# Sharing the count-limit check of the head sub-windows between ScalarE and VectorE, with the matching loop and semaphore changes on three engines

A Trainium2 kernel in raw Bass, reviewed for correctness before it was run.

## The reference

~~~python
import numpy as np
import jax
import jax.numpy as jnp
def _softmax(x, axis=-1):
    return jax.nn.softmax(x, axis=axis)
def _gelu(x):
    return jax.nn.gelu(x, approximate=True)
def _silu(x):
    return jax.nn.silu(x)
def _sigmoid(x):
    return jax.nn.sigmoid(x)
def _layernorm(x, axis=-1, eps=1e-05):
    m = jnp.mean(x, axis=axis, keepdims=True)
    v = jnp.var(x, axis=axis, keepdims=True)
    return (x - m) / jnp.sqrt(v + eps)
def _scatter_add(tgt, idx, src, axis=0):
    return tgt.at[idx].add(src)
def _segment_sum(src, seg, n):
    return jax.ops.segment_sum(src, seg, n)
kernel_name = 'mk_gnn_preln_d2_gnn_r8_1e7563'
def setup_inputs(seed: int=0):
    np.random.seed(seed)
    _w = jnp.asarray
    def _rec_inputs():
        import jax
        import jax.numpy as jnp
        _gk = jax.random.key(seed)
        x = -0.000202 + 1 * jax.random.normal(jax.random.fold_in(_gk, 1), (12500, 64), jnp.float32)
        src = jax.random.randint(jax.random.fold_in(_gk, 2), (200000,), 0, 12500, jnp.int32)
        dst = jnp.minimum((12500 * jax.random.uniform(jax.random.fold_in(_gk, 3), (200000,)) ** 2.0).astype(jnp.int32), 99999)
        _o = jnp.argsort(dst, stable=True)
        src = src[_o]
        dst = dst[_o]
        edge_attr_50 = jax.random.uniform(jax.random.fold_in(_gk, 12), (200000, 50), jnp.float32, 0.0, 1)
        return (x, src, dst, edge_attr_50)
    x, src, dst, edge_attr_50 = _rec_inputs()
    def _L0_gnn_setup():
        import jax, jax.numpy as jnp
        import numpy as np
        N = 12500
        E = 200000
        D_IN, D_H, D_OUT = (64, 64, 64)
        def _gcn_conv(x, W, b, src, dst, norm):
            h = x @ W
            msg = h[src] * norm[:, None]
            out = jax.ops.segment_sum(msg, dst, num_segments=N)
            return out + b
        key = jax.random.key(seed)
        ks = jax.random.split(key, 8)
        node_embed = jax.random.normal(ks[0], (N, D_IN), dtype=jnp.float32)
        message_edge = jax.random.randint(ks[1], (2, E), 0, N, dtype=jnp.int32)
        s = 0.05
        W1 = jax.random.normal(ks[2], (D_IN, D_H), dtype=jnp.float32) * s
        b1 = jnp.zeros((D_H,), dtype=jnp.float32)
        W2 = jax.random.normal(ks[3], (D_H, D_H), dtype=jnp.float32) * s
        b2 = jnp.zeros((D_H,), dtype=jnp.float32)
        W3 = jax.random.normal(ks[4], (D_H, D_OUT), dtype=jnp.float32) * s
        b3 = jnp.zeros((D_OUT,), dtype=jnp.float32)
        return {'node_embed': node_embed, 'message_edge': message_edge, 'W1': W1, 'b1': b1, 'W2': W2, 'b2': b2, 'W3': W3, 'b3': b3}
    _L0_gnn_all = _L0_gnn_setup()
    _L0_gnn_in = {k: v for k, v in _L0_gnn_all.items() if k in ('W1', 'b1', 'W2', 'b2', 'W3', 'b3')}
    del _L0_gnn_all
    def _L1_gnn_setup():
        import jax, jax.numpy as jnp
        import numpy as np
        N_NODES = 12500
        N_EDGES = 200000
        D_IN = 64
        D_RADIAL = 50
        D_HIDDEN = 64
        D_OUT = 64
        key = jax.random.key(seed)
        ks = jax.random.split(key, 10)
        x = jax.random.normal(ks[0], (N_NODES, D_IN), dtype=jnp.float32)
        edge_basis = jax.random.uniform(ks[1], (N_EDGES, D_RADIAL), dtype=jnp.float32)
        src = jax.random.randint(ks[2], (N_EDGES,), 0, N_NODES, dtype=jnp.int32)
        dst = jax.random.randint(ks[3], (N_EDGES,), 0, N_NODES, dtype=jnp.int32)
        def lin(k, fan_in, fan_out):
            k1, k2 = jax.random.split(k)
            bound = 1.0 / np.sqrt(fan_in)
            W = jax.random.uniform(k1, (fan_out, fan_in), minval=-bound, maxval=bound, dtype=jnp.float32)
            b = jax.random.uniform(k2, (fan_out,), minval=-bound, maxval=bound, dtype=jnp.float32)
            return (W, b)
        W_pre, b_pre = lin(ks[4], D_IN, D_HIDDEN)
        W_rad, b_rad = lin(ks[5], D_RADIAL, D_HIDDEN)
        W_post, b_post = lin(ks[6], D_HIDDEN, D_OUT)
        return {'x': x, 'edge_basis': edge_basis, 'src': src, 'dst': dst, 'W_pre': W_pre, 'b_pre': b_pre, 'W_rad': W_rad, 'b_rad': b_rad, 'W_post': W_post, 'b_post': b_post}
    _L1_gnn_all = _L1_gnn_setup()
    _L1_gnn_in = {k: v for k, v in _L1_gnn_all.items() if k in ('W_pre', 'b_pre', 'W_rad', 'b_rad', 'W_post', 'b_post')}
    del _L1_gnn_all
    return {'x': x, 'src': src, 'dst': dst, 'edge_attr_50': edge_attr_50, 'L0_gnn_W1': _L0_gnn_in['W1'], 'L0_gnn_b1': _L0_gnn_in['b1'], 'L0_gnn_W2': _L0_gnn_in['W2'], 'L0_gnn_b2': _L0_gnn_in['b2'], 'L0_gnn_W3': _L0_gnn_in['W3'], 'L0_gnn_b3': _L0_gnn_in['b3'], 'L1_gnn_W_pre': _L1_gnn_in['W_pre'], 'L1_gnn_b_pre': _L1_gnn_in['b_pre'], 'L1_gnn_W_rad': _L1_gnn_in['W_rad'], 'L1_gnn_b_rad': _L1_gnn_in['b_rad'], 'L1_gnn_W_post': _L1_gnn_in['W_post'], 'L1_gnn_b_post': _L1_gnn_in['b_post']}
def reference(x, src, dst, edge_attr_50, L0_gnn_W1, L0_gnn_b1, L0_gnn_W2, L0_gnn_b2, L0_gnn_W3, L0_gnn_b3, L1_gnn_W_pre, L1_gnn_b_pre, L1_gnn_W_rad, L1_gnn_b_rad, L1_gnn_W_post, L1_gnn_b_post):
    import jax
    import jax.numpy as jnp
    def _L0_gnn_ref(node_embed, message_edge, W1, b1, W2, b2, W3, b3):
        import jax, jax.numpy as jnp
        import numpy as np
        N = 12500
        E = 200000
        D_IN, D_H, D_OUT = (64, 64, 64)
        def _gcn_conv(x, W, b, src, dst, norm):
            h = x @ W
            msg = h[src] * norm[:, None]
            out = jax.ops.segment_sum(msg, dst, num_segments=N)
            return out + b
        loop = jnp.arange(N, dtype=message_edge.dtype)
        src = jnp.concatenate([message_edge[0], loop])
        dst = jnp.concatenate([message_edge[1], loop])
        deg = jax.ops.segment_sum(jnp.ones_like(dst, dtype=jnp.float32), dst, num_segments=N)
        dinv = jnp.where(deg > 0, jax.lax.rsqrt(deg), 0.0)
        norm = dinv[src] * dinv[dst]
        x = jax.nn.relu(_gcn_conv(node_embed, W1, b1, src, dst, norm))
        x = jax.nn.relu(_gcn_conv(x, W2, b2, src, dst, norm))
        return _gcn_conv(x, W3, b3, src, dst, norm)
    def _L1_gnn_ref(x, edge_basis, src, dst, W_pre, b_pre, W_rad, b_rad, W_post, b_post):
        import jax, jax.numpy as jnp
        import numpy as np
        N_NODES = 12500
        N_EDGES = 200000
        D_IN = 64
        D_RADIAL = 50
        D_HIDDEN = 64
        D_OUT = 64
        hv = x @ W_pre.T + b_pre
        filt = edge_basis @ W_rad.T + b_rad
        msg = hv[src] * filt
        h = jax.ops.segment_sum(msg, dst, num_segments=N_NODES)
        return jax.nn.silu(h @ W_post.T + b_post)
    edge_index = jnp.stack([src, dst])
    h = jnp.maximum(_layernorm(x, axis=-1), 0.0)
    x = x + _L0_gnn_ref(h, edge_index, L0_gnn_W1, L0_gnn_b1, L0_gnn_W2, L0_gnn_b2, L0_gnn_W3, L0_gnn_b3)
    h = jnp.maximum(_layernorm(x, axis=-1), 0.0)
    x = x + _L1_gnn_ref(h, edge_attr_50, src, dst, L1_gnn_W_pre, L1_gnn_b_pre, L1_gnn_W_rad, L1_gnn_b_rad, L1_gnn_W_post, L1_gnn_b_post)
    return x
_drawn_inputs = setup_inputs
def setup_inputs(seed=0):
    import zlib
    import numpy as np
    out = dict(_drawn_inputs(seed))
    spreads = {'L0_gnn_b1': (0.0, 0.8), 'L0_gnn_b2': (0.0, 0.298), 'L0_gnn_b3': (0.0, 0.1)}
    factors = {'L0_gnn_W1': 3.163, 'L0_gnn_W2': 3.169}
    for name, (base, spread) in spreads.items():
        noise = np.random.default_rng([zlib.crc32(name.encode()), seed]).standard_normal(out[name].shape)
        drawn = base * np.exp(spread * noise) if base else spread * noise
        out[name] = jnp.asarray(drawn.astype(out[name].dtype))
    for name, factor in factors.items():
        out[name] = (out[name] * factor).astype(out[name].dtype)
    return out
~~~

## The kernel before

This version passed the check below.

Parts that the change does not touch are left out, as marked.

~~~python
from contextlib import ExitStack
import concourse.bass as bass
import numpy as np
from concourse import mybir
F32 = mybir.dt.float32
BF16 = mybir.dt.bfloat16
F16 = mybir.dt.float16
F8 = mybir.dt.float8e4
I32 = mybir.dt.int32
ALU = mybir.AluOpType
ACT = mybir.ActivationFunctionType
AX = mybir.AxisListType
REDUCE = bass.bass_isa.ReduceOp
P = 128
NODES, EDGES, D, RADIAL = 12500, 200000, 64, 50
WINDOWS = -(-NODES // P)
LAST = NODES - (WINDOWS - 1) * P
PAD_NODES = WINDOWS * P
SPAN = 160
MORE = 128
SUMS = PAD_NODES + SPAN
BLOCK_TILES = 8
BLOCK = BLOCK_TILES * P
BLOCKS = -(-EDGES // BLOCK)
TILES = BLOCKS * BLOCK_TILES
SLOTS = 4
ROUNDS = BLOCKS // SLOTS
ROUND_TILES = SLOTS * BLOCK_TILES
GATHERED = 16 * BLOCK_TILES
GROUP = 7
GROUPS = WINDOWS // GROUP
HEAD = 38
PAIRS = HEAD // 2
SUB = 16
SUBS = HEAD * P // SUB
JOINT = SUB * WINDOWS
MAIN = 3
EXTRA = 2
COUNT_MAX = 16
GCN_LAYERS = 3
PASSES = GCN_LAYERS + 1
EPS = 1e-5
assert BLOCKS % SLOTS == 0 and WINDOWS % GROUP == 0 and GROUPS % 2 == 0 and HEAD % 2 == 0
def PROJECT(p):
    return 2 * p
def COLLECT(p):
    return 2 * p + 1
POST = 2 * GCN_LAYERS + 1
def gnn_program(nc, x, src, dst, radial, W1, b1, W2, b2, W3, b3, W_pre, b_pre, W_rad, b_rad, W_post, b_post, out):
    ctx = ExitStack()
    with ctx:
        def sbuf(name, shape, dt=F32):
            return ctx.enter_context(nc.sbuf_tensor(name, shape, dt))
        def sem(name):
            return ctx.enter_context(nc.semaphore(name))
        def cut(buffer, at, n):
            return buffer[:, at:at + n]
        table = nc.dram_tensor("table", (PAD_NODES, D), F32, kind="Internal").ap()
        table_pw = table.rearrange("(p w) f -> p w f", w=WINDOWS)
        counts = nc.dram_tensor("counts", (HEAD, P, WINDOWS * P // 4), F32, kind="Internal").ap()
        row_i = sbuf("row_i", [P, TILES], I32)
        dst_rel = sbuf("dst_rel", [P, TILES])
        row_stage = sbuf("row_stage", [P, ROUND_TILES], I32)
        node = sbuf("node", [P, WINDOWS, D])
        joint_flat = node[:, :, :].rearrange("p w f -> p (w f)").bitcast(F16)
        joint_main = [[joint_flat[:, k * JOINT:(k + 1) * JOINT] for k in range(a * MAIN, (a + 1) * MAIN)]
# ... lines 67 to 69 left out
        xs = cut(wide, 0, WINDOWS * D).rearrange("p (w f) -> p w f", f=D)
        src_rem = cut(wide, WINDOWS * D, TILES // 2).bitcast(F16)
        joint_of = cut(wide, WINDOWS * D + TILES, TILES)
        parts = wide[:, :].bitcast(BF16).rearrange("p (w n) -> p w n", n=3 * D)
        ring = sbuf("ring", [P, 4 * TILES])
        src_i = cut(ring, 0, TILES).bitcast(I32)
        dst_i = cut(ring, TILES, TILES).bitcast(I32)
        dst_rem = cut(ring, 2 * TILES, TILES // 2).bitcast(BF16)
        dst_win = cut(ring, 3 * TILES, TILES // 2).bitcast(BF16)
        count_bytes = ring[:, :].rearrange("p (h n) -> p h n", h=2)
        count_ring = ring[:, :].bitcast(F8).rearrange("p (h q n) -> p h q n", h=2, n=P)
# ... lines 81 to 88 left out
        src_main = [cut(hot, a * MAIN * P // 2, MAIN * P // 2).bitcast(F16).rearrange("p (n k) -> p n k", n=P)
                    for a in range(2)]
        src_extra = [cut(hot, MAIN * P + a * EXTRA * P // 2, EXTRA * P // 2).bitcast(F16).rearrange("p (n k) -> p n k", n=P)
                     for a in range(2)]
        unused = [cut(hot, (MAIN + EXTRA) * P + a * JOINT // 2, JOINT // 2).bitcast(BF16) for a in range(2)]
        stage_nf = cut(hot, 0, 2 * GROUP * D).rearrange("p (h w f) -> p h w f", h=2, f=D)
        onehot_more = sbuf("onehot_more", [P, BLOCK_TILES, MORE])
# ... lines 96 to 102 left out
        iota_joint = cut(rows_flat, 0, JOINT // 2).bitcast(F16)
        sub_start = cut(rows_flat, JOINT // 2, SUBS)
        msg_flat = sbuf("msg_flat", [P, 2 * BLOCK_TILES * D])
        msg = msg_flat[:, :].rearrange("p (a n) -> p a n", a=2)
# ... lines 107 to 111 left out
        range_p1 = cut(msg_flat, 2 * BLOCKS, 2 * BLOCKS)
        joint_extra = [[joint_flat[:, k * JOINT:(k + 1) * JOINT] for k in range(2 * MAIN, 2 * MAIN + EXTRA)],
                       [cut(msg_flat, 0, JOINT // 2).bitcast(F16),
                        cut(rows_flat, JOINT // 2 + SUBS, JOINT // 2).bitcast(F16)]]
        stage_fn = sbuf("stage_fn", [P, 2, GROUP * P])
        sub_count = stage_fn[0:1, 0, 0:SUBS]
        sub_end = stage_fn[0:1, 0, SUBS:2 * SUBS]
        sub_tmp = stage_fn[0:1, 1, 0:SUBS]
        sub_i = stage_fn[0:1, 1, SUBS:2 * SUBS].bitcast(I32)
        tmp = sbuf("tmp", [P, GROUP, D])
        iota_i = tmp[:, :, :].rearrange("p w f -> p (w f)").bitcast(I32)
# ... lines 123 to 134 left out
        more = sbuf("more", [1, BLOCKS], I32)
        sub_tile = sbuf("sub_tile", [1, SUBS], I32)
        sub_more = sbuf("sub_more", [1, SUBS], I32)
        found = sbuf("found", [P, SUBS])
        found_ring = sbuf("found_ring", [P, 2, P // SUB])
        excess = sbuf("excess", [P, SUBS])
        check_p = sbuf("check_p", [P, 3])
        check = sbuf("check", [P, 3])
# ... lines 143 to 158 left out
        B_PRE, B_POST = 3, 4
        ps = ctx.enter_context(nc.psum_tensor("ps", [P, 8, 512], F32))
# ... lines 161 to 167 left out
        ps_sub = ps[0:1, 4, 0:P // SUB * HEAD]
        ps_count = [ps[:, 4 * a:4 * a + 4, 0:JOINT // 4] for a in range(2)]
        loaded = sem("loaded")
        xs_cleared = sem("xs_cleared")
        xs_loaded = sem("xs_loaded")
        radial_ones = sem("radial_ones")
        radial_loaded = [sem(f"radial_loaded{j}") for j in range(SLOTS)]
        gathered = [sem(f"gathered{j}") for j in range(SLOTS)]
        gather_turn = sem("gather_turn")
        sp_turn = sem("sp_turn")
        pe_turn = sem("pe_turn")
        act_turn = sem("act_turn")
        dve_turn = sem("dve_turn")
        consts_made = sem("consts_made")
        row_ready = sem("row_ready")
        block_range = sem("block_range")
        range_all = sem("range_all")
        step = sem("step")
        deg_hot = sem("deg_hot")
        deg_used = sem("deg_used")
        deg_ready = sem("deg_ready")
        sub_counted = sem("sub_counted")
        sub_ready = sem("sub_ready")
        main_rel = sem("main_rel")
        main_ready = sem("main_ready")
        main_used = sem("main_used")
        extra_rel = [sem(f"extra_rel{a}") for a in range(2)]
        extra_ready = [sem(f"extra_ready{a}") for a in range(2)]
        extra_used = [sem(f"extra_used{a}") for a in range(2)]
        built = sem("built")
        sub_copied = sem("sub_copied")
        found_kept = sem("found_kept")
        window_full = sem("window_full")
        counts_written = [sem(f"counts_written{h}") for h in range(2)]
        check_ready = sem("check_ready")
        check_all = sem("check_all")
        mode_ready = sem("mode_ready")
        rows_staged = sem("rows_staged")
        slot_free = sem("slot_free")
        onehot_ready = sem("onehot_ready")
        split_step = sem("split_step")
        split_ready = sem("split_ready")
        summed = sem("summed")
        more_rel = sem("more_rel")
        more_ready = sem("more_ready")
        more_summed = sem("more_summed")
        more_added = sem("more_added")
        counts_loaded = [sem(f"counts_loaded{h}") for h in range(2)]
        parts_ready = sem("parts_ready")
        dense_ready = sem("dense_ready")
        dense_summed = sem("dense_summed")
        dense_taken = sem("dense_taken")
        filter_ready = sem("filter_ready")
        msg_ready = sem("msg_ready")
        root_wanted = sem("root_wanted")
        root_ready = sem("root_ready")
        sums_done = sem("sums_done")
# ... lines 225 to 235 left out
        N_LOADS = 4 + 5 + 5 + 2
        N_CONSTS = 11
        def groups(g, n=1):
            return bass.ds(g * GROUP, n * GROUP)
        def nodes(g):
            return bass.ds(g * (GROUP * P), GROUP * P)
        def over_features(column):
            return column.unsqueeze(2).to_broadcast((P, column.shape[1], D))
        def over_windows(row, n):
            return row.unsqueeze(1).to_broadcast((P, n, D))
        class Pass:
            def __init__(self, eng, p):
                low = ROUNDS - 2
                if p < GCN_LAYERS:
                    self.first = eng.value_load(mode[0:1, 0:1], min_val=0, max_val=low)
                    self.rounds = eng.value_load(mode[0:1, 1:2], min_val=2, max_val=ROUNDS)
                    self.pairs = eng.value_load(mode[0:1, 2:3], min_val=0, max_val=PAIRS)
                    self.before = eng.snap(self.rounds * p) if p else 0
                else:
                    gcn = eng.value_load(mode[0:1, 1:2], min_val=2, max_val=ROUNDS)
                    self.first, self.rounds, self.pairs = 0, ROUNDS, None
                    self.before = eng.snap(gcn * GCN_LAYERS)
# ... lines 258 to 270 left out
        def dense_turn(eng, pair_next, end, work, h, last):
            pair = eng.snap(pair_next, min_val=0, max_val=PAIRS)
            with eng.If(pair < end):
                work(below(pair), h)
                if last:
                    eng.reg_add(pair_next, pair_next, 1)
        def dense_rest(eng, pairs, pair_next, work):
            first = eng.snap(pair_next, min_val=0, max_val=PAIRS)
            with eng.If(first < pairs):
                with eng.Fori(first, pairs) as pair:
# ... lines 281 to 356 left out
        def _(pool):
            nc.gpsimd.memset(xs[:, WINDOWS - 1, :], 0.0).then_inc(xs_cleared, 1)
            nc.gpsimd.memset(ident[:, :], 0.0).then_inc(consts_made, 1)
            nc.gpsimd.memset(zeros16[:, :], 0.0).then_inc(consts_made, 1)
            nc.gpsimd.memset(less_max[:, :], -float(COUNT_MAX)).then_inc(consts_made, 1)
            nc.gpsimd.iota(iota_i[:, 0:SPAN], pattern=[[1, SPAN]], base=0, channel_multiplier=0).then_inc(consts_made, 1)
            nc.gpsimd.iota(iota_i[:, SPAN:SPAN + WINDOWS], pattern=[[MORE, WINDOWS]], base=SPAN,
# ... lines 364 to 368 left out
            nc.gpsimd.iota(iota_main, pattern=[[1, P], [0, MAIN]], base=0, channel_multiplier=0,
                           allow_small_or_imprecise_dtypes=True).then_inc(consts_made, 1)
            nc.gpsimd.iota(sub_start, pattern=[[-JOINT, SUBS]], base=0, channel_multiplier=0,
                           allow_small_or_imprecise_dtypes=True).then_inc(consts_made, 1)
            nc.gpsimd.iota(block_no[:, :], pattern=[[1, BLOCKS]], base=0, channel_multiplier=0,
# ... lines 374 to 377 left out
            pool.wait_ge(block_range, 2)
            nc.gpsimd.partition_all_reduce(range_p1, range_p, P, REDUCE.max).then_inc(range_all, 1)
            pool.wait_ge(check_ready, 3)
            nc.gpsimd.partition_all_reduce(check[:, :], check_p[:, :], P, REDUCE.add).then_inc(check_all, 1)
            pool.wait_ge(mode_ready, 1)
            for p in range(PASSES):
                at = Pass(pool, p)
                pool.wait_ge(table_written, 16 * GROUPS * (p + 1))
                with pool.Fori(0, at.rounds) as i:
                    for j in range(SLOTS):
                        pool.wait_ge(rows_staged, at.turn(i, j + 1))
                        pool.sem_inc(gather_turn, 1)
                        for k in range(BLOCK_TILES):
                            c = j * BLOCK_TILES + k
# ... lines 392 to 399 left out
        def _(act):
# ... lines 401 to 405 left out
                    act.wait_ge(h_ready, g2 * 2 + (p * GROUPS + h + 1))
                    nc.scalar.activation(stage_nf[:, h, :, :], node[:, groups(g2 * 2 + h), :], ACT.Relu).then_inc(nf_staged, 1)
                def transposed(g2, h):
                    act.wait_ge(flipped, g2 * 2 + (p * GROUPS + h + 1))
                    nc.scalar.copy(stage_fn[0:D, h, :], ps_t[h][0:D, 0:GROUP * P]).then_inc(fn_staged, 1)
                by_turns(act, features, transposed)
            def stage_sums(s, g2, h, rows):
                act.wait_ge(z_ready, g2 * 2 + (s * GROUPS + h - 1))
                nc.scalar.copy(stage_fn[0:rows, h, :], sumT[0:rows, nodes(g2 * 2 + h)]).then_inc(fn_staged, 1)
            act.sem_inc(sub_copied, 2)
            for h in range(2):
                act.sem_inc(counts_written[h], 16)
            square_root(0, root[:, :], deg[:, :])
            act.wait_ge(consts_made, N_CONSTS)
            with act.Fori(0, PAIRS) as i:
                for h in range(2):
                    act.wait_ge(counts_written[h], i * 16 + 16)
                    for s in range(P // SUB):
                        sub = i * (2 * P // SUB) + (h * (P // SUB) + s)
                        act.wait_ge(built, i * (2 * P // SUB) + (h * (P // SUB) + s + 1))
                        act.sem_inc(act_turn, 1)
                        of = ps_count[s % 2].rearrange("p a (d q) -> p a d q", q=WINDOWS)
                        to = count_ring[:, h, :, s * SUB:(s + 1) * SUB].rearrange("p q (a d) -> p a d q", a=4)
                        copied = nc.scalar.activation(to, of, ACT.Identity, saturate=True,
                                                      accum_out=found_ring[:, h, s:s + 1])
                        if s == P // SUB - 1:
                            copied.then_inc(window_full, 1)
                        act.wait_ge(sub_copied, i * (2 * P // SUB) + (h * (P // SUB) + s + 1))
                        nc.scalar.activation(unused[s % 2].rearrange("p (a n) -> p a n", a=4), ps_count[s % 2], ACT.Relu,
                                             bias=less_max[:, :],
                                             accum_out=excess[:, bass.ds(sub, 1)]).then_inc(sub_copied, 1)
                    act.wait_ge(window_full, i * 2 + (h + 1))
                    nc.scalar.copy(found[:, bass.ds(i * (2 * P // SUB) + h * (P // SUB), P // SUB)],
                                   found_ring[:, h, :]).then_inc(found_kept, 1)
            square_root(1, std[:, :], var[:, :])
            act.wait_ge(row_ready, 1)
            act.wait_ge(mode_ready, 1)
            for p in range(PASSES):
                project(p)
                at = Pass(act, p)
                with act.Fori(0, at.rounds) as i:
                    for j in range(SLOTS):
                        act.wait_ge(slot_free, at.turn(i, j + 1))
                        nc.scalar.copy(row_stage[:, j * BLOCK_TILES:(j + 1) * BLOCK_TILES],
                                       row_i[:, bass.ds(at.round(i) * ROUND_TILES + j * BLOCK_TILES, BLOCK_TILES)]
                                       ).then_inc(rows_staged, 1)
                act.wait_ge(sums_done, p + 1)
                if p < GCN_LAYERS:
                    with act.Fori(0, GROUPS // 2) as g2:
                        for h in range(2):
                            stage_sums(COLLECT(p), g2, h, P)
                if p == GCN_LAYERS - 1:
                    square_root(2, std[:, :], var[:, :])
            with act.Fori(0, GROUPS // 2) as g2:
                for h in range(2):
                    stage_sums(POST, g2, h, D)
# ... lines 462 to 464 left out
        def _(dve):
# ... lines 466 to 471 left out
            def layernorm(n):
                then(nc.vector.tensor_reduce(mean[:, :], xs, AX.X, ALU.add))
                settle()
                then(nc.vector.tensor_scalar(mean[:, :], mean[:, :], 1.0 / D, None, ALU.mult))
# ... lines 476 to 478 left out
                at = steps[0]
                with dve.Fori(0, GROUPS) as g:
                    dve.wait_ge(step, g * 2 + at)
                    nc.vector.tensor_tensor(tmp[:, :, :], node[:, groups(g), :], node[:, groups(g), :],
                                            ALU.mult).then_inc(step, 1)
                    dve.wait_ge(step, g * 2 + (at + 1))
                    nc.vector.tensor_reduce(var[:, groups(g)], tmp[:, :, :], AX.X, ALU.add).then_inc(step, 1)
                steps[0] += 2 * GROUPS
                settle()
# ... lines 488 to 493 left out
            def one_hot(to, columns, tile0, rel):
                for k in range(BLOCK_TILES):
                    one = nc.vector.tensor_scalar(to[:, k, :], columns, rel[:, bass.ds(tile0 + k, 1)], None,
                                                  ALU.is_equal)
                return one
# ... lines 499 to 520 left out
            def add_more(at, i, j):
                n = dve.value_load(more[0:1, bass.ds(at.block(i, j), 1)], min_val=0, max_val=WINDOWS)
                with dve.If(n > 0):
# ... lines 524 to 526 left out
                    with dve.Fori(0, n) as m:
                        nc.vector.tensor_scalar(rel_more[:, :], dst_rel[:, bass.ds(at.block(i, j) * BLOCK_TILES, BLOCK_TILES)],
                                                start[:, bass.ds(m, 1)], None, ALU.subtract).then_inc(more_rel, 1)
                        dve.wait_ge(more_rel, dve.snap(count))
                        one_hot(onehot_more, iota[:, 0:MORE], 0, rel_more).then_inc(more_ready, 1)
# ... lines 532 to 539 left out
            def take_dense(p, i, h):
                dve.wait_ge(dense_ready, i * 2 + (p * HEAD + h + 3))
                nc.vector.tensor_reduce(dense_sum[:, h, :], ps_dense[:, h, :].rearrange("p (c f) -> p f c", c=3),
                                        AX.X, ALU.add).then_inc(dense_summed, 1)
                dve.wait_ge(dense_summed, i * 2 + (p * HEAD + h + 1))
                mine = node[:, bass.ds(i * 2 + h, 1), :].rearrange("p a f -> p (a f)")
# ... lines 546 to 599 left out
            by_block = dst_rel[:, :].rearrange("p (b k) -> p b k", k=BLOCK_TILES)
            nc.vector.tensor_reduce(range_p[:, 0:BLOCKS], by_block, AX.X, ALU.min, negate=True).then_inc(block_range, 1)
            nc.vector.tensor_reduce(range_p[:, BLOCKS:], by_block, AX.X, ALU.max).then_inc(block_range, 1)
            settle()
            then(nc.vector.tensor_single_scalar(row_i[:, :], src_i, P - 1, ALU.bitwise_and))
# ... lines 605 to 611 left out
            then(nc.vector.tensor_reduce(pick[:, :], ident[:, :].rearrange("p (s n) -> p s n", n=SUB), AX.X, ALU.add))
            with dve.Fori(0, BLOCKS // 2) as b2:
                for a in range(2):
                    dve.wait_ge(deg_used, b2 * 2 + (a + 1))
                    tiles = bass.ds(b2 * (2 * BLOCK_TILES) + a * BLOCK_TILES, BLOCK_TILES)
                    tile_hots(rem_hot[:, a, :, :], iota_block, dst_rem[:, tiles])
                    tile_hots(win_hot[:, a, :, :], iota_block[:, 0:WINDOWS, :], dst_win[:, tiles]).then_inc(deg_hot, 1)
# ... lines 619 to 626 left out
            settle()
            then(nc.vector.tensor_scalar(span_f[:, :], span_f[:, :], float(MORE - SPAN), 0.0, ALU.add, ALU.max))
            settle()
            then(nc.vector.tensor_copy(span_i[:, :], span_f[:, :]))
            settle()
            then(nc.vector.memset(sumT[:, :], 0.0))
            then(nc.vector.tensor_single_scalar(more[:, :], span_i[:, :], MORE.bit_length() - 1, ALU.logical_shift_right))
            then(nc.vector.tensor_scalar(span_f[:, :], range_p1[0:1, BLOCKS:], float(HEAD * P), float(4 * BLOCKS),
                                         ALU.is_lt, ALU.mult))
            settle()
            then(nc.vector.tensor_tensor(span_f[:, :], span_f[:, :], block_no[:, :], ALU.add))
            settle()
            then(nc.vector.tensor_reduce(mode_f[:, 3:4], span_f[:, :], AX.X, ALU.min))
            dve.wait_ge(deg_used, BLOCKS + 2)
            nc.vector.tensor_copy(deg[:, :], ps_deg).then_inc(deg_ready, 1)
# ... lines 642 to 656 left out
            shifted(sub_tile[:, :], sub_tmp)
            then(nc.vector.tensor_scalar(sub_tmp, sub_end, -1.0, 0.0, ALU.add, ALU.max))
            settle()
            shifted(sub_more[:, :], sub_tmp)
            then(nc.vector.tensor_tensor(sub_tmp, sub_more[:, :], sub_tile[:, :], ALU.subtract))
            settle()
            then(nc.vector.tensor_scalar(sub_tmp, sub_tmp, float(1 - MAIN + EXTRA - 1), 0.0, ALU.add, ALU.max))
            settle()
            then(nc.vector.tensor_copy(sub_i, sub_tmp))
            settle()
            nc.vector.tensor_single_scalar(sub_more[:, :], sub_i, EXTRA.bit_length() - 1,
                                           ALU.logical_shift_right).then_inc(sub_ready, 1)
            nc.vector.tensor_reduce(check_p[:, 2:3], deg[:, 0:HEAD], AX.X, ALU.add).then_inc(check_ready, 1)
            dve.wait_ge(check_ready, 1)
            nc.vector.tensor_scalar(deg[:, :], deg[:, :], 1.0, None, ALU.add).then_inc(root_wanted, 1)
            dve.wait_ge(root_ready, 1)
            then(nc.vector.reciprocal(dinv[:, :], root[:, :]))
            extra_turn = [dve.alloc_register(f"dve_extra{a}") for a in range(2)]
            for turn in extra_turn:
                dve.reg_mov(turn, 1)
            def extra_hots(a, sub, t):
                turn = dve.snap(extra_turn[a], min_val=1, max_val=1 << 16)
                dve.wait_ge(extra_used[a], turn)
                nc.vector.tensor_scalar(joint_rel[:, 2 + a, 0:EXTRA], joint_of[:, bass.ds(t, EXTRA)],
                                        sub_start[:, bass.ds(sub, 1)], None, ALU.add).then_inc(extra_rel[a], 1)
                tile_hots(src_extra[a], iota_main[:, :, 0:EXTRA], src_rem[:, bass.ds(t, EXTRA)])
                dve.wait_ge(extra_rel[a], turn)
                for k in range(EXTRA):
                    made = nc.vector.tensor_scalar(joint_extra[a][k], iota_joint, joint_rel[:, 2 + a, k:k + 1],
                                                   None, ALU.is_equal)
                made.then_inc(extra_ready[a], 1)
                dve.reg_add(extra_turn[a], extra_turn[a], 1)
            def extra_tile(t0, step):
                return nc.s_assert_within(
                    t0 + step * EXTRA + MAIN, 0, TILES - EXTRA,
                    skip_runtime_bounds_check_because="an edge of the head lies in the tile, and the last "
                                                      "EXTRA tiles hold none")
            dve.wait_ge(sub_ready, 1)
            with dve.Fori(0, SUBS // 2) as s2:
                for a in range(2):
                    sub = s2 * 2 + a
                    t0 = dve.value_load(sub_tile[0:1, bass.ds(sub, 1)], min_val=0, max_val=EDGES // P)
                    n = dve.value_load(sub_more[0:1, bass.ds(sub, 1)], min_val=0, max_val=TILES // EXTRA)
                    dve.wait_ge(main_used, s2 * 2 + (a + 1))
                    nc.vector.tensor_scalar(joint_rel[:, a, :], joint_of[:, bass.ds(t0, MAIN)],
                                            sub_start[:, bass.ds(sub, 1)], None, ALU.add).then_inc(main_rel, 1)
                    tile_hots(src_main[a], iota_main, src_rem[:, bass.ds(t0, MAIN)])
                    dve.wait_ge(main_rel, s2 * 2 + (a + 1))
                    for k in range(MAIN):
                        made = nc.vector.tensor_scalar(joint_main[a][k], iota_joint, joint_rel[:, a, k:k + 1],
                                                       None, ALU.is_equal)
                    made.then_inc(main_ready, 1)
                    with dve.If(n > 1):
                        with dve.Fori(0, n >> 1) as m2:
                            for b in range(2):
                                extra_hots(b, sub, extra_tile(t0, m2 * 2 + b))
                    with dve.If((n & 1) > 0):
                        extra_hots(0, sub, extra_tile(t0, n - 1))
            dve.wait_ge(sub_copied, SUBS + 2)
            dve.wait_ge(found_kept, HEAD)
            nc.vector.tensor_reduce(check_p[:, 0:1], found[:, :], AX.X, ALU.add).then_inc(check_ready, 1)
            nc.vector.tensor_reduce(check_p[:, 1:2], excess[:, :], AX.X, ALU.add).then_inc(check_ready, 1)
            layernorm(2)
            dve.wait_ge(check_all, 1)
            then(nc.vector.tensor_tensor(mean[:, 0:1], check[:, 0:1], check[:, 2:3], ALU.is_equal))
            then(nc.vector.tensor_scalar(mean[:, 1:2], check[:, 1:2], 0.0, None, ALU.is_equal))
            settle()
            then(nc.vector.tensor_tensor(mean[:, 2:3], mean[:, 0:1], mean[:, 1:2], ALU.mult))
            settle()
            then(nc.vector.tensor_scalar(gate[:, :], mean[:, 2:3], -1.0, 1.0, ALU.mult, ALU.add))
            then(nc.vector.tensor_copy(mode[:, 3:4], mode_f[:, 3:4]))
            settle()
            then(nc.vector.tensor_single_scalar(mode[:, 3:4], mode[:, 3:4], SLOTS.bit_length() - 1,
                                                ALU.logical_shift_right))
            settle()
            then(nc.vector.tensor_scalar(mode_f[:, 0:1], mode[:, 3:4], float(ROUNDS - 2), mean[0:1, 2:3],
                                         ALU.min, ALU.mult))
            then(nc.vector.tensor_scalar(mode_f[:, 2:3], mean[0:1, 2:3], float(PAIRS), None, ALU.mult))
            settle()
            then(nc.vector.tensor_scalar(mode_f[:, 1:2], mode_f[:, 0:1], -1.0, float(ROUNDS), ALU.mult, ALU.add))
            settle()
            nc.vector.tensor_copy(mode[:, 0:3], mode_f[:, 0:3]).then_inc(mode_ready, 1)
            dve.wait_ge(mode_ready, 1)
            count = dve.alloc_register("dve_count")
            dve.reg_mov(count, 1)
            pair_taken = [dve.alloc_register(f"dve_pair{h}") for h in range(2)]
            dve.sem_inc(split_ready, 1)
            def z_of(s, g2, h):
                dve.wait_ge(z_ready, g2 * 2 + (s * GROUPS + h + 1))
                return ps_z[:, h, 0:GROUP * D].rearrange("p (w f) -> p w f", f=D)
            for p in range(PASSES):
                at = steps[0]
                with dve.Fori(0, GROUPS // 2) as g2:
                    for h in range(2):
                        mine = node[:, groups(g2 * 2 + h), :]
# ... lines 752 to 788 left out
                n_steps = 1 if p < GCN_LAYERS - 1 else 3
                with dve.Fori(0, GROUPS // 2) as g2:
                    for h in range(2):
                        g = g2 * 2 + h
# ... lines 793 to 812 left out
            with dve.Fori(0, GROUPS // 2) as g2:
                for h in range(2):
# ... lines 815 to 821 left out
                    dve.wait_ge(out_ready, g2 * 2 + (h + 1))
                    nc.vector.tensor_scalar(tmp[:, :, :], mine, -87.0, None, ALU.max).then_inc(y_ready, 1)
                    dve.wait_ge(exp_ready, g2 * 2 + (h + 1))
                    nc.vector.tensor_scalar(tmp[:, :, :], tmp[:, :, :], 1.0, None, ALU.add).then_inc(step, 1)
# ... lines 826 to 832 left out
        def _(pe):
# ... lines 834 to 873 left out
            def edge_pass(p):
# ... lines 875 to 878 left out
                if not messages:
                    pe.wait_ge(parts_ready, p + 1)
                    pe.reg_mov(pair_next, 0)
                with pe.Fori(0, at.rounds) as i:
                    for j in range(SLOTS):
                        if messages:
# ... lines 885 to 895 left out
                        else:
                            pe.wait_ge(split_ready, at.turn(i, j + 2))
                            product_split(ps_sum[:, j % 2, 0:SPAN], j).then_inc(summed, 1)
                        n = pe.value_load(more[0:1, bass.ds(at.block(i, j), 1)], min_val=0, max_val=WINDOWS)
                        with pe.If(n > 0):
                            with pe.Fori(0, n):
                                pe.wait_ge(more_ready, pe.snap(count))
                                product(ps_more[0:D, :], j, onehot_more, messages).then_inc(more_summed, 1)
# ... lines 904 to 906 left out
                if not messages:
                    dense_rest(pe, at.pairs, pair_next, dense)
            pe.sem_inc(deg_used, 2)
            pe.sem_inc(dense_ready, 2)
            pe.sem_inc(main_used, 2)
            for a in range(2):
                pe.sem_inc(extra_used[a], 1)
            pe.sem_inc(summed, 2)
            pe.wait_ge(loaded, 16 * N_LOADS)
            pe.wait_ge(consts_made, N_CONSTS)
# ... lines 917 to 922 left out
            deg_block(0, 0, True, False)
            deg_block(1, 1, False, False)
            with pe.Fori(1, BLOCKS // 2 - 1) as b2:
                for a in range(2):
                    deg_block(b2 * 2 + a, a, False, False)
            deg_block(BLOCKS - 2, 0, False, False)
            deg_block(BLOCKS - 1, 1, False, True)
            pe.wait_ge(deg_ready, 1)
            for s in range(P // SUB):
                n = nc.tensor.matmul(ps_sub[:, s * HEAD:(s + 1) * HEAD], pick[:, s:s + 1], deg[:, 0:HEAD],
                                     start=True, stop=True)
            n.then_inc(sub_counted, 1)
            extra_turn = [pe.alloc_register(f"pe_extra{a}") for a in range(2)]
            for turn in extra_turn:
                pe.reg_mov(turn, 1)
            def joint_tile(to, sources, joint, k, first):
                for c in range(4):
                    m = nc.tensor.matmul(to[:, c, :], sources[:, :, k], joint[k][:, c * (JOINT // 4):(c + 1) * (JOINT // 4)],
                                         start=first, stop=True, skip_group_check=not first)
                return m
            def extra_tiles(to, a):
                pe.wait_ge(extra_ready[a], pe.snap(extra_turn[a]))
                for k in range(EXTRA):
                    m = joint_tile(to, src_extra[a], joint_extra[a], k, False)
                m.then_inc(extra_used[a], 1)
                pe.reg_add(extra_turn[a], extra_turn[a], 1)
            pe.wait_ge(sub_ready, 1)
            with pe.Fori(0, SUBS // 2) as s2:
                for a in range(2):
                    n = pe.value_load(sub_more[0:1, bass.ds(s2 * 2 + a, 1)], min_val=0, max_val=TILES // EXTRA)
                    pe.wait_ge(sub_copied, s2 * 2 + (a + 1))
                    pe.wait_ge(main_ready, s2 * 2 + (a + 1))
                    pe.sem_inc(pe_turn, 1)
                    for k in range(MAIN):
                        m = joint_tile(ps_count[a], src_main[a], joint_main[a], k, k == 0)
                    m.then_inc(main_used, 1)
                    with pe.If(n > 1):
                        with pe.Fori(0, n >> 1):
                            for b in range(2):
                                extra_tiles(ps_count[a], b)
                    with pe.If((n & 1) > 0):
                        extra_tiles(ps_count[a], 0)
                    nc.tensor.matmul(ps_count[a][:, 3, 0:1], zeros16[:, :], zeros16[:, 0:1],
                                     start=False, stop=True, skip_group_check=True).then_inc(built, 1)
            pe.wait_ge(mode_ready, 1)
            count = pe.alloc_register("pe_count")
            pe.reg_mov(count, 1)
            pair_next = pe.alloc_register("pe_pair")
            for p in range(PASSES):
                project(p, (w_gcn + [w_pre])[p][:, :])
                edge_pass(p)
                if p < GCN_LAYERS:
                    with pe.Fori(0, GROUPS // 2) as g2:
                        for h in range(2):
                            product_z(COLLECT(p), g2, h, both_halves[:, :])
            with pe.Fori(0, GROUPS // 2) as g2:
                for h in range(2):
                    product_z(POST, g2, h, w_post[:, :])
def kernel(x, src, dst, edge_attr_50, L0_gnn_W1, L0_gnn_b1, L0_gnn_W2, L0_gnn_b2, L0_gnn_W3, L0_gnn_b3,
           L1_gnn_W_pre, L1_gnn_b_pre, L1_gnn_W_rad, L1_gnn_b_rad, L1_gnn_W_post, L1_gnn_b_post):
    import concourse.bacc as bacc
    from concourse.bass_utils import run_bass_kernel_spmd
    def by_tile(a, fill):
        a = np.concatenate([np.asarray(a), np.full(BLOCKS * BLOCK - EDGES, fill, np.int32)])
        return np.ascontiguousarray(a.reshape(TILES, P).T)
    def row(b):
        return np.ascontiguousarray(np.asarray(b).reshape(1, -1))
# ... lines 990 to 1006 left out
    args = {name: nc.dram_tensor(f"in_{name}", a.shape, mybir.dt.from_np(a.dtype), kind="ExternalInput").ap()
            for name, a in arrays.items()}
    out = nc.dram_tensor("out", (NODES, D), F32, kind="ExternalOutput").ap()
# ... lines 1010 to 1013 left out
~~~

## The change

For each of the 304 sub-windows, ScalarE reads the counts in PSUM twice: once to store them as FP8, and once through a Relu that sums whatever exceeds `COUNT_MAX`. The change takes the second read away from one sub-window in four. There VectorE takes the largest count with a `tensor_reduce`, and a single later instruction turns the maxima into excesses. The PE and VectorE loops are unrolled by four, and a new semaphore `max_kept` keeps PE from overwriting the counts before the maximum is taken.

~~~diff
--- before.py
+++ after.py
@@ -35,8 +35,9 @@
 SUBS = HEAD * P // SUB
 JOINT = SUB * WINDOWS
 MAIN = 3
 EXTRA = 2
+CHECK_EVERY, CHECK_AT = 4, 2
 COUNT_MAX = 16
 GCN_LAYERS = 3
 PASSES = GCN_LAYERS + 1
 EPS = 1e-5
@@ -193,8 +194,9 @@
         main_used = sem("main_used")
         extra_rel = [sem(f"extra_rel{a}") for a in range(2)]
         extra_ready = [sem(f"extra_ready{a}") for a in range(2)]
         extra_used = [sem(f"extra_used{a}") for a in range(2)]
+        max_kept = sem("max_kept")
         built = sem("built")
         sub_copied = sem("sub_copied")
         found_kept = sem("found_kept")
         window_full = sem("window_full")
@@ -429,8 +431,11 @@
                         copied = nc.scalar.activation(to, of, ACT.Identity, saturate=True,
                                                       accum_out=found_ring[:, h, s:s + 1])
                         if s == P // SUB - 1:
                             copied.then_inc(window_full, 1)
+                        if s % CHECK_EVERY == CHECK_AT:
+                            copied.then_inc(sub_copied, 1)
+                            continue
                         act.wait_ge(sub_copied, i * (2 * P // SUB) + (h * (P // SUB) + s + 1))
                         nc.scalar.activation(unused[s % 2].rearrange("p (a n) -> p a n", a=4), ps_count[s % 2], ACT.Relu,
                                              bias=less_max[:, :],
                                              accum_out=excess[:, bass.ds(sub, 1)]).then_inc(sub_copied, 1)
@@ -690,19 +695,21 @@
                 return nc.s_assert_within(
                     t0 + step * EXTRA + MAIN, 0, TILES - EXTRA,
                     skip_runtime_bounds_check_because="an edge of the head lies in the tile, and the last "
                                                       "EXTRA tiles hold none")
+            dve.sem_inc(max_kept, 1)
             dve.wait_ge(sub_ready, 1)
-            with dve.Fori(0, SUBS // 2) as s2:
-                for a in range(2):
-                    sub = s2 * 2 + a
+            with dve.Fori(0, SUBS // CHECK_EVERY) as s4:
+                for c in range(CHECK_EVERY):
+                    a = c % 2
+                    sub = s4 * CHECK_EVERY + c
                     t0 = dve.value_load(sub_tile[0:1, bass.ds(sub, 1)], min_val=0, max_val=EDGES // P)
                     n = dve.value_load(sub_more[0:1, bass.ds(sub, 1)], min_val=0, max_val=TILES // EXTRA)
-                    dve.wait_ge(main_used, s2 * 2 + (a + 1))
+                    dve.wait_ge(main_used, s4 * CHECK_EVERY + (c + 1))
                     nc.vector.tensor_scalar(joint_rel[:, a, :], joint_of[:, bass.ds(t0, MAIN)],
                                             sub_start[:, bass.ds(sub, 1)], None, ALU.add).then_inc(main_rel, 1)
                     tile_hots(src_main[a], iota_main, src_rem[:, bass.ds(t0, MAIN)])
-                    dve.wait_ge(main_rel, s2 * 2 + (a + 1))
+                    dve.wait_ge(main_rel, s4 * CHECK_EVERY + (c + 1))
                     for k in range(MAIN):
                         made = nc.vector.tensor_scalar(joint_main[a][k], iota_joint, joint_rel[:, a, k:k + 1],
                                                        None, ALU.is_equal)
                     made.then_inc(main_ready, 1)
@@ -711,11 +718,19 @@
                             for b in range(2):
                                 extra_hots(b, sub, extra_tile(t0, m2 * 2 + b))
                     with dve.If((n & 1) > 0):
                         extra_hots(0, sub, extra_tile(t0, n - 1))
+                    if c == CHECK_AT + 1:
+                        dve.wait_ge(built, s4 * CHECK_EVERY + (CHECK_AT + 1))
+                        nc.vector.tensor_reduce(excess[:, bass.ds(s4 * CHECK_EVERY + CHECK_AT, 1)],
+                                                ps_count[CHECK_AT % 2], AX.XY, ALU.max).then_inc(max_kept, 1)
             dve.wait_ge(sub_copied, SUBS + 2)
             dve.wait_ge(found_kept, HEAD)
             nc.vector.tensor_reduce(check_p[:, 0:1], found[:, :], AX.X, ALU.add).then_inc(check_ready, 1)
+            by_max = excess[:, :].rearrange("p (s c) -> p s c", c=CHECK_EVERY)[:, :, CHECK_AT]
+            dve.wait_ge(max_kept, SUBS // CHECK_EVERY + 1)
+            then(nc.vector.tensor_scalar(by_max, by_max, -float(COUNT_MAX), 0.0, ALU.add, ALU.max))
+            settle()
             nc.vector.tensor_reduce(check_p[:, 1:2], excess[:, :], AX.X, ALU.add).then_inc(check_ready, 1)
             layernorm(2)
             dve.wait_ge(check_all, 1)
             then(nc.vector.tensor_tensor(mean[:, 0:1], check[:, 0:1], check[:, 2:3], ALU.is_equal))
@@ -946,13 +961,16 @@
                     m = joint_tile(to, src_extra[a], joint_extra[a], k, False)
                 m.then_inc(extra_used[a], 1)
                 pe.reg_add(extra_turn[a], extra_turn[a], 1)
             pe.wait_ge(sub_ready, 1)
-            with pe.Fori(0, SUBS // 2) as s2:
-                for a in range(2):
-                    n = pe.value_load(sub_more[0:1, bass.ds(s2 * 2 + a, 1)], min_val=0, max_val=TILES // EXTRA)
-                    pe.wait_ge(sub_copied, s2 * 2 + (a + 1))
-                    pe.wait_ge(main_ready, s2 * 2 + (a + 1))
+            with pe.Fori(0, SUBS // CHECK_EVERY) as s4:
+                for c in range(CHECK_EVERY):
+                    a = c % 2
+                    n = pe.value_load(sub_more[0:1, bass.ds(s4 * CHECK_EVERY + c, 1)], min_val=0, max_val=TILES // EXTRA)
+                    pe.wait_ge(sub_copied, s4 * CHECK_EVERY + (c + 1))
+                    if c == (CHECK_AT + 2) % CHECK_EVERY:
+                        pe.wait_ge(max_kept, s4 + 1)
+                    pe.wait_ge(main_ready, s4 * CHECK_EVERY + (c + 1))
                     pe.sem_inc(pe_turn, 1)
                     for k in range(MAIN):
                         m = joint_tile(ps_count[a], src_main[a], joint_main[a], k, k == 0)
                     m.then_inc(main_used, 1)
~~~

## The check

The check is the build for the chip, then a run in the instruction-level simulator with its race detector on. The run must end, and the outputs must be finite and agree with the reference within bounds. The ways it can end:

A. it passes
B. a data race: two accesses to the same memory (SBUF, PSUM or DRAM) that nothing orders, a PSUM bank conflict among them
C. a semaphore race: a wait that different increments can meet, or an increment or clear that is not ordered with a wait and can change what the wait sees
D. deadlock or hang: instructions wait on each other for ever, whether the build finds the cycle, the simulator stops, or the run times out
E. NaN or inf turns up in an output or on the way
F. wrong values: finite, but they differ from the reference by more than the check allows
G. a read of memory that was never written or still holds another tile's data, or an access out of bounds
H. the build refuses the kernel: no space, an operand or instruction that the hardware rules do not allow, or a check of the builder such as low-precision accumulation
I. the chip stops the program with an error

## The review, before the run

Numbers used: `SUBS` is 304, `P // SUB` is 8 and `SUBS // CHECK_EVERY` is 76. The checked sub-windows have `s` equal to 2 or 6. All of them are even, so all use `ps_count[0]`, PSUM banks 0 to 3 on all 128 partitions.

**Two readers of `ps_count[0]`: least trusted.** For sub-window 2, ScalarE passes `act.wait_ge(built, ...)` at 3. It then runs the Identity activation over the four banks into `count_ring`.
VectorE runs its `tensor_reduce` over the same `ps_count[CHECK_AT % 2]` after `dve.wait_ge(built, s4 * CHECK_EVERY + (CHECK_AT + 1))`, which is also 3. Both are released by the same PE increment.
Nothing orders one against the other. VectorE does not wait for the `sub_copied` increment on the copy, and ScalarE does not wait for `max_kept`. The one-hot work for sub-window 3 may delay VectorE, but that is timing only. Each instruction covers 1568 elements, so overlap is likely.
As a plain data hazard this is harmless, since both only read. As a PSUM access it is not: the Trainium skill's "PSUM — Partial Sum Buffer" page says that two engines on the same bank and quadrant collide, a ScalarE read with a VectorE read included, and that the readers can get wrong data. The old code kept both reads on ScalarE and could not meet this. A wait on `sub_copied >= sub + 3` for the checked sub-window would have ordered the pair. The open question is whether the race detector counts two reads of a bank as a conflict.

**PE overwrite of `ps_count[0]`.** Sub-window 4 waits for `sub_copied >= 5`. That is 2 initial plus sub-windows 0, 1 and 2, so the copy is done. It also waits for `max_kept >= 2`, so the first maximum is done. Safe. Odd sub-windows use banks 4 to 7 and need no new wait.

**Counts.**
- `sub_copied` still gets one increment per sub-window, from the copy or the Relu, and ends at 306 = `SUBS + 2`.
- `max_kept` ends at 1 + 76 = 77, which is the final wait. VectorE cannot run ahead, because the next reduce needs a `built` that lies behind PE's wait.
- `window_full` rides on `s == 7` and the new increment on 2 and 6, so no copy carries both.
- `main_used`, `main_rel` and `main_ready` waits are all `sub + 1`, the same values as before.

**Deadlock.** At the end of `c == 3` VectorE waits only for sub-window 2 to be built. All of that sub-window's main and extra tiles were issued in the `c == 2` step. Extras of sub-window 3 need PE to work in `ps_count[1]`, which waits for sub-windows 0 and 1 to be copied, not for `max_kept`. No cycle.

**`unused` reuse.** The Relu of sub-window 4 waits for `sub_copied >= 5`, after sub-window 0 last wrote `unused[0]`. Sub-window 3 likewise waits past sub-window 1. Safe.

**`excess`.** ScalarE fills 228 columns and VectorE 76, so none is unwritten. The final reduction follows the waits for `SUBS + 2` and 77, and `settle()` stands between the in-place `by_max` update and the sum.

**Shapes and rules.** `ps_count[0]` is [P, 4, 392], and `AX.XY` leaves [P, 1], matching the one-column destination. The largest column index is 302. `by_max` is [P, 76] with step 4. Everything is F32, and one PSUM input is allowed on VectorE. One more semaphore stays below the 256 on the core, of which some are reserved.

**Numerics.** The maximum less 16, clamped at 0, is zero exactly when the old summed excess is zero. Only the comparison with 0.0 uses the result, so the gate decides the same.

Every address dependency, count and shape closes. The one suspicion that no line closes is the unordered ScalarE and VectorE access to banks 0 to 3.

Chances: A 39%, B 52%, C 2%, D 2%, E 0.5%, F 1%, G 1%, H 2%, I 0.5%.

Forecast: B

## The result

The version failed with a data race.

~~~text
PsumBankConflict: PSUM bank conflict (core 0): DVE READ(ps) and the earlier Activation READ(ps) both use PSUM bank 0, partitions 0-31, and nothing orders them: the earlier instruction is Activation instruction #6 and engine DVE is only synchronized with Activation instructions through #5. Two engines may not access one 2048-byte PSUM bank within the same 32-partition quadrant at the same time, reads included and whether or not their bytes overlap (here partitions 0-127 on Activation and 0-127 on DVE): the bank is one single-ported RAM per partition and the hardware does not arbitrate. On trn2 the NEFF runs to completion and NRT reports TRAINIUM_NC_ERROR_TYPE_PSUM_COLLISION (NRT_EXEC_COMPLETED_WITH_ERR, code 1004), a colliding read can return corrupted data and a colliding Activation or DVE write is mostly dropped; measured for every pairing of a PE write, an Activation read or write and a DVE read or write in one block, clean across quadrants and across banks. Order the two with a semaphore wait, or put them on different banks. (neuron-cc's scheduler fences such pairs, in a pass concourse does not run; Tile serializes the accesses to each PSUM bank.)
Prior Instruction I-1032 : ACT Activation out=[dt.float8e4@ring_set+32:[[25088, 128], [1, 16], [128, 98]], dt.float32@found_ring_set+2:[[16, 128], [1, 1]]] in=[dt.float32@ps_set:[[4096, 128], [512, 4], [1, 392]], 0, 1, 0] func=ActivationFunctionType.AntCustom ant_func=identity_sat240 func_id=1  update:S[sub_copied]++1
Current Instruction I-2567 : DVE TensorReduce out=[dt.float32@excess_set:R[DVE_tmp_2568][[304, 128], [1, 1]]] in=[dt.float32@ps_set:[[4096, 128], [512, 4], [1, 392]]] op=AluOpType.max axis=AxisListType.XY  update:S[max_kept]++1
~~~

## The repair

A later version passed the same check. Against the failing version:

~~~diff
--- before.py
+++ after.py
@@ -714,19 +714,19 @@
                                                        None, ALU.is_equal)
                     made.then_inc(main_ready, 1)
                     with dve.If(n > 1):
                         with dve.Fori(0, n >> 1) as m2:
                             for b in range(2):
                                 extra_hots(b, sub, extra_tile(t0, m2 * 2 + b))
                     with dve.If((n & 1) > 0):
                         extra_hots(0, sub, extra_tile(t0, n - 1))
                     if c == CHECK_AT + 1:
-                        dve.wait_ge(built, s4 * CHECK_EVERY + (CHECK_AT + 1))
+                        dve.wait_ge(sub_copied, s4 * CHECK_EVERY + (CHECK_AT + 3))
                         nc.vector.tensor_reduce(excess[:, bass.ds(s4 * CHECK_EVERY + CHECK_AT, 1)],
                                                 ps_count[CHECK_AT % 2], AX.XY, ALU.max).then_inc(max_kept, 1)
             dve.wait_ge(sub_copied, SUBS + 2)
             dve.wait_ge(found_kept, HEAD)
             nc.vector.tensor_reduce(check_p[:, 0:1], found[:, :], AX.X, ALU.add).then_inc(check_ready, 1)
             by_max = excess[:, :].rearrange("p (s c) -> p s c", c=CHECK_EVERY)[:, :, CHECK_AT]
             dve.wait_ge(max_kept, SUBS // CHECK_EVERY + 1)
             then(nc.vector.tensor_scalar(by_max, by_max, -float(COUNT_MAX), 0.0, ALU.add, ALU.max))
             settle()
~~~

## Why

The fault is one missing order between two readers of `ps_count[0]`, which is PSUM banks 0 to 3 on all 128 partitions.

For a checked sub-window, ScalarE waits `act.wait_ge(built, ...)` and then issues the Identity activation that copies `ps_count[s % 2]` into `count_ring`. The new VectorE line waits `dve.wait_ge(built, s4 * CHECK_EVERY + (CHECK_AT + 1))` and then reduces `ps_count[CHECK_AT % 2]`. For sub-window 2 both waits want `built` to reach 3, so one increment by PE releases both engines. `built` proves only that PE has finished writing. It says nothing of whether ScalarE has finished reading.

No other wait supplies that order. VectorE's other waits in the step, on `main_used`, `main_rel`, `extra_used` and `extra_rel`, come from PE or from VectorE itself. PE starts sub-window 2 after `sub_copied >= 3`, which is two initial increments plus sub-window 0. It starts sub-window 3, whose extra tiles VectorE may wait for, after `sub_copied >= 4`, which adds only sub-window 1. So nothing that VectorE waits on requires the copy of sub-window 2. In the other direction, ScalarE has no wait on `max_kept`.

The tool's message fits. The earlier instruction writes `ring` at offset 32 and `found_ring` at offset 2. In `count_ring` the offset is `h` * 12544 + `s` * 16 bytes, and in `found_ring` it is `h` * 8 + `s`. Both give `h` = 0 and `s` = 2, a checked sub-window. It carries `S[sub_copied]++1`, the increment that the change put on the copy. The current instruction is the `max` reduce over the same [4 banks, 392] pattern, with `S[max_kept]++1`. Both only read, but a bank may not serve two engines in one quadrant at once, so the detector reports a `PsumBankConflict`. The same pair exists for each of the 76 checked sub-windows.

The old code could not meet this. There ScalarE made both reads of the counts, one after the other on one engine, and the VectorE loop read no PSUM.

The repair replaces one line by `dve.wait_ge(sub_copied, s4 * CHECK_EVERY + (CHECK_AT + 3))`. The value is right: two initial increments plus one for each of sub-windows 0 to 4 * `s4` + 2 make 4 * `s4` + 5. The last of these increments is attached to the copy itself, so the wait passes only when that read has completed. The dependency on PE is not lost, because that copy waited for the same `built` value.

The far side was already closed. ScalarE next reads these banks for the following even sub-window, after its `built`. PE writes that sub-window only after `pe.wait_ge(max_kept, s4 + 1)`, which requires the reduce.

The repair is therefore a cure: it orders the two accesses and does not merely quiet the detector. It adds no cycle, since the copy needs from VectorE only work issued before this wait (the tiles up to the `c == 2` step and the earlier maxima), and the repaired version passed. The unrolling by four, the `continue`, `max_kept`, the `by_max` arithmetic and the strided `excess` columns are unchanged in the passing version and play no part in the fault.

The printed ScalarE addresses do not contain the trip of `i`. The evidence does not show how far the two reads overlapped in time, or what the extra wait costs.

## On a chip

It would do harm on a chip whenever the two reads use one bank at the same time: the tool message and the Trainium skill's PSUM page both say that a ScalarE read and a VectorE read of one bank and quadrant raise `PSUM_COLLISION`, end with status 1004 and can return wrong data. The copied counts and `found_ring` on one side, and the maximum in `excess` on the other, could then be corrupted. How often they would overlap was not run.

## The review in hindsight

The forecast and the named place were right. The deciding step was to ask which increment releases each reader, and to see that "Both are released by the same PE increment." It then looked for an order in both directions, through `sub_copied` and through `max_kept`, and found none. The wait it offered, `sub_copied >= sub + 3`, is the repair's: with `sub` = 4 * `s4` + 2 it is 4 * `s4` + 5.

Two weaknesses are real but small. The review said that "overlap is likely" from the 1568 elements alone, without working out when VectorE reaches the reduce after the one-hots of sub-window 3. The finding did not need that claim, because the detector reports missing order.

It also kept 39% on a pass because of "whether the race detector counts two reads of a bank as a conflict". The rule it had just cited treats read against read as a collision, so that rule already favoured B more strongly.

## What to carry to other kernels

When a second engine takes over one of several reads of a PSUM tile, order it against the reader that stays as well as against the writer. Two waits on the producer's same semaphore value release both readers together. The Trainium skill's "PSUM — Partial Sum Buffer" page counts two reads by different engines in one bank and quadrant at the same time as a collision, so "both only read" does not clear the pair. A wait on the first reader's completion increment, counted with its initial credits, orders the second read after the first if the increment rides on the first reader's last access to those banks, and it keeps the dependency on the writer if the first reader waited for the writer. Check also what orders the next write, and the first reader's next read, after the second reader.
